# A change to a kernel

A Trainium2 kernel in raw Bass. Each change is traced through the code before it is run; then its result is given, and at the end why.

## The inputs

From the reference program:

~~~python
kernel_name = 'mk_prb_d1_jaxref_r8_58dbd1'
_drawn_inputs = setup_inputs
def setup_inputs(seed: int=0):
    np.random.seed(seed)
    _w = jnp.asarray
    def _L0_attn_setup():
        import jax, jax.numpy as jnp
        import numpy as np
        import math
        H = 16
        EPS = 1e-05
        key = jax.random.key(seed)
        ks = jax.random.split(key, 4)
        B, T, D = (2, 256, 128)
        s = 1.0 / math.sqrt(D)
        return {'x': jax.random.normal(ks[0], (B, T, D), dtype=jnp.float32), 'ln_g': jnp.ones((D,), jnp.float32), 'ln_b': jnp.zeros((D,), jnp.float32), 'Wq': jax.random.normal(ks[1], (D, D), jnp.float32) * s, 'bq': jnp.zeros((D,), jnp.float32), 'Wk': jax.random.normal(ks[2], (D, D), jnp.float32) * s, 'bk': jnp.zeros((D,), jnp.float32), 'Wv': jax.random.normal(ks[3], (D, D), jnp.float32) * s, 'bv': jnp.zeros((D,), jnp.float32)}
    _L0_attn_in = _L0_attn_setup()
    def _L0_ffn_setup():
        import jax, jax.numpy as jnp
        import numpy as np
        B, S, DIM = (2, 256, 128)
        HID = 256
        E, NSH, TOPK = (8, 2, 2)
        def _ffn(x, w1, w2, w3):
            return jax.nn.silu(x @ w1.T) * (x @ w3.T) @ w2.T
        key = jax.random.key(seed)
        ks = jax.random.split(key, 8)
        sc = 0.02
        return {'x': jax.random.normal(ks[0], (B, S, DIM), jnp.float32), 'router_w': jax.random.normal(ks[1], (E, DIM), jnp.float32) * sc, 'expert_bias': jnp.zeros((E,), jnp.float32), 'w1': jax.random.normal(ks[2], (E, HID, DIM), jnp.float32) * sc, 'w3': jax.random.normal(ks[3], (E, HID, DIM), jnp.float32) * sc, 'w2': jax.random.normal(ks[4], (E, DIM, HID), jnp.float32) * sc, 'sw1': jax.random.normal(ks[5], (NSH, HID, DIM), jnp.float32) * sc, 'sw3': jax.random.normal(ks[6], (NSH, HID, DIM), jnp.float32) * sc, 'sw2': jax.random.normal(ks[7], (NSH, DIM, HID), jnp.float32) * sc}
    _L0_ffn_in = _L0_ffn_setup()
    _d = {'L0_attn_x': _L0_attn_in['x'], 'L0_attn_ln_g': _L0_attn_in['ln_g'], 'L0_attn_ln_b': _L0_attn_in['ln_b'], 'L0_attn_Wq': _L0_attn_in['Wq'], 'L0_attn_bq': _L0_attn_in['bq'], 'L0_attn_Wk': _L0_attn_in['Wk'], 'L0_attn_bk': _L0_attn_in['bk'], 'L0_attn_Wv': _L0_attn_in['Wv'], 'L0_attn_bv': _L0_attn_in['bv'], 'L0_ffn_router_w': _L0_ffn_in['router_w'], 'L0_ffn_expert_bias': _L0_ffn_in['expert_bias'], 'L0_ffn_w1': _L0_ffn_in['w1'], 'L0_ffn_w3': _L0_ffn_in['w3'], 'L0_ffn_w2': _L0_ffn_in['w2'], 'L0_ffn_sw1': _L0_ffn_in['sw1'], 'L0_ffn_sw3': _L0_ffn_in['sw3'], 'L0_ffn_sw2': _L0_ffn_in['sw2']}
    _x0 = _d['L0_attn_x']
    _d['L0_attn_x'] = jax.random.normal(jax.random.fold_in(jax.random.key(seed), 1), (16, 512, 128), dtype=_x0.dtype)
    del _x0
    return _d
def setup_inputs(seed=0):
    import zlib
    import numpy as np
    out = dict(_drawn_inputs(seed))
    spreads = {'L0_attn_ln_g': (1.0, 0.6),
     'L0_attn_ln_b': (0.0, 0.391),
     'L0_attn_bq': (0.0, 2.0),
     'L0_attn_bk': (0.0, 2.0),
     'L0_attn_bv': (0.0, 0.401),
     'L0_ffn_expert_bias': (0.0, 0.8)}
    factors = {'L0_ffn_router_w': 8.0,
     'L0_ffn_w1': 8.0,
     'L0_ffn_w3': 8.0,
     'L0_ffn_w2': 8.0,
     'L0_ffn_sw1': 4.926,
     'L0_ffn_sw3': 4.899,
     'L0_ffn_sw2': 4.91}
    for name, (base, spread) in spreads.items():
        noise = np.random.default_rng([zlib.crc32(name.encode()), seed]).standard_normal(out[name].shape)
        drawn = base * np.exp(spread * noise) if base else spread * noise
        out[name] = jnp.asarray(drawn.astype(out[name].dtype))
    for name, factor in factors.items():
        out[name] = (out[name] * factor).astype(out[name].dtype)
    return out
~~~

## The kernel

This version passes the check below. Parts that the changes do not touch are left out, as marked.

~~~python
from contextlib import ExitStack
import concourse.bass as bass
from concourse import mybir
F32 = mybir.dt.float32
F32R = mybir.dt.float32r
U32 = mybir.dt.uint32
ALU = mybir.AluOpType
ACT = mybir.ActivationFunctionType
AX_X = mybir.AxisListType.X
P = 128
EPS = 1e-5
TERMS = 4
GROUP = 4
HI_SLOTS_Q = (0, 1)
LO_SLOT_Q = 2
HI_SLOTS_K = (0, 2)
LO_SLOT_K = 1
SHIFT_SLOT = 3
PROBS_RING = 4
TOP_K = 2
BANKS = 3
FAR_BELOW = -3.0e38
def prenorm_attention_moe(nc, x, vecs, wqkv, experts, router, router_bias, rank, tile_no, tri, ident_in, out):
    B, T, D = x.shape
    E = router.shape[1]
    NE = experts.shape[1]
    HID = experts.shape[2] // 3
    NB = T // P
    TB = B * NB
    HC = HID // P
    HEADS = 16
    DH = D // HEADS
    GROUPS = HEADS // GROUP
    SCALE = float(DH) ** -0.5
# ... lines 35 to 45 stand in the diff
        def keep(name, shape, dt):
            return outer.enter_context(nc.sbuf_tensor(name, shape, dt))
        ident = keep("ident", [P, P], F32)
        xn = keep("xn", [P, TB, D], F32)
        r2 = keep("r2", [P, TB], F32)
# ... lines 51 to 56 stand in the diff
        routed_block(nc, env)
        attention_block(nc, env)
def attention_block(nc, env):
    vecs, wqkv, out = (env[k] for k in ("vecs", "wqkv", "out"))
    B, T, D, NB, NE, HID, DH, HEADS, GROUPS, ROWS, G_ALL, SCALE = (
        env[k] for k in ("B", "T", "D", "NB", "NE", "HID", "DH", "HEADS", "GROUPS", "ROWS", "G_ALL", "SCALE"))
    routed_dram, base_dram, ident, xn_all, r2_all, picks, slots = (
        env[k] for k in ("routed_dram", "base_dram", "ident", "xn", "r2", "picks", "slots"))
    LAST_PREP = B - 2
    with ExitStack() as ctx:
        def sb(name, shape, dt):
            return ctx.enter_context(nc.sbuf_tensor(name, shape, dt))
        def sem(name):
            return ctx.enter_context(nc.semaphore(name))
# ... lines 71 to 75 left out
        xn = sb("xn_tile", [P, 2, NB, D], F32)
        xa = sb("xa", [P, NB, D], F32)
        r2 = sb("r2_tile", [P, NB], F32)
        slot = sb("slot_tile", [P, TOP_K, NB], U32)
        pick = sb("pick_tile", [P, TOP_K, NB], F32)
        routed = sb("routed", [P, TOP_K, NB, D], F32)
        base = sb("base", [P, 2, NB, D], F32)
        total = sb("total", [P, 2, NB, D], F32)
# ... lines 84 to 103 left out
        ps_out = ctx.enter_context(nc.psum_tensor("ps_out", [P, T], F32))
        ps_misc = ctx.enter_context(nc.psum_tensor("ps_misc", [P, T], F32))
# ... lines 106 to 133 left out
        TOTAL = TOP_K + 3
# ... lines 135 to 494 left out
        def _(dve):
# ... lines 496 to 510 left out
            def round_terms(kind, n, par):
                dve.wait_ge(misc_emptied, use_of(kind, n) + 1)
                src = {"q": qT, "k": kT}[kind]
                if kind == "q":
                    dst = q_terms[:, par, HI_SLOTS_Q[0]:HI_SLOTS_Q[1] + 1, :]
                else:
                    dst = k_terms[:, par, HI_SLOTS_K[0]:HI_SLOTS_K[1] + 1:2, :]
# ... lines 518 to 527 left out
            def finish_output(use, G, g, par, b_before=None):
# ... lines 529 to 536 left out
                dst = attn[:, par, :, g * GROUP * DH:(g + 1) * GROUP * DH].rearrange("p n (j d) -> p n j d", d=DH)
# ... lines 538 to 571 left out
            batches(dve, body)
            finish_output(misc_before(B - 1, GROUPS - 1) + 1, G_ALL - 1, GROUPS - 1, (B - 1) % 2)
def route_block(nc, env):
# ... lines 575 to 582 stand in the diff
    ROW = P // CHUNK
    with ExitStack() as ctx:
        def sb(name, shape, dt=F32):
            return ctx.enter_context(nc.sbuf_tensor(name, shape, dt))
        def sem(name):
# ... lines 588 to 615 stand in the diff
        cleared = sem("r_cleared")
        bn_done = sem("bn_done")
        moments_ready = sem("moments_ready")
# ... lines 619 to 621 left out
        xnT_ready = sem("xnT_ready")
        logitsT_done = sem("logitsT_done")
        logitsT_read = sem("logitsT_read")
# ... lines 625 to 638 stand in the diff
                sp.dma_start(xn[:, n * NB:(n + 1) * NB, :],
                             x[n].rearrange("(n p) d -> p n d", p=P)).then_inc(x_loaded[n], 16)
                if n == 1:
                    sp.dma_start(ident[:, :], ident_in).then_inc(params, 16)
                    sp.dma_start(w_router[:, :], router).then_inc(params, 16)
                    sp.dma_start(bias8[:, :], router_bias.partition_broadcast(P)).then_inc(params, 16)
                    sp.dma_start(rank8[:, :], rank.partition_broadcast(P)).then_inc(params, 16)
# ... lines 646 to 655 stand in the diff
            pool.memset(minus_half[:, :], -0.5).then_inc(consts, 1)
            pool.memset(zeros[:, :, :], 0.0).then_inc(consts, 1)
            pool.wait_ge(consts, 1)
            for c in range(CHUNKS):
# ... lines 660 to 663 left out
                pool.tensor_tensor(r2[:, t], coef[:, 5, t], minus_half[:, :], ALU.pow).then_inc(coef_step, 1)
        @block.tensor
        def _(pe):
            def logits(c):
# ... lines 668 to 682 left out
            for n in range(B):
                for part in normed:
                    pe.wait_ge(part, (n + 1) * NB // 2)
                if n >= 2:
                    pe.wait_ge(xnT_ready, n - 1)
                for t in range(NB):
                    mm = pe.transpose(ps_turn[:, n % 2, t * P:(t + 1) * P], xn[:, n * NB + t, :], ident[:, :])
                mm.then_inc(turned, 1)
# ... lines 691 to 702 stand in the diff
                act.wait_ge(coef_step, n // CHUNK * COEF + 3)
                for t in range(n * NB + NB // 2, (n + 1) * NB):
                    act.activation(xn[:, t, :], xn[:, t, :], ACT.Identity, bias=coef[:, 2, t:t + 1],
                                   scale=coef[:, 1, t:t + 1]).then_inc(normed[1], 1)
            def read_turned(n):
                act.wait_ge(turned, n + 1)
                if n >= 2 * CHUNK:
                    act.wait_ge(logitsT_done, n // CHUNK - 1)
                act.activation(xnT[:, n // CHUNK % 2, n % CHUNK, :], ps_turn[:, n % 2, :],
                               ACT.Copy).then_inc(xnT_ready, 1)
            for n in range(B + 1):
                if n < B:
# ... lines 715 to 725 stand in the diff
            def statistics(n):
                dve.wait_ge(x_loaded[n], 16)
                if n >= 2:
                    dve.wait_ge(moments_ready, (n - 1) * NB)
                for t in range(NB):
                    dve.bn_stats(bn[:, n % 2, t, :], xn[:, n * NB + t, :]).then_inc(bn_done, 1)
# ... lines 732 to 742 left out
            def coefficients(c):
                mean, var, ve, r, bias, vr, vrr, ve2 = parts(c)
                done = c * COEF
# ... lines 746 to 764 left out
            def read_logits(c):
                dve.wait_ge(logits_done, c + 1)
                src = ps_logits[:, :].rearrange("p (t j r) -> p j t r", t=NB, j=CHUNK)[:, :, :, 0:E]
                dst = logits_all[:, c * CB:(c + 1) * CB, :].rearrange("p (j t) e -> p j t e", j=CHUNK)
                bias = bias8[:, :].rearrange("p (o u e) -> p o u e", o=1, u=1).broadcast_to([P, CHUNK, NB, E])
                dve.tensor_tensor(dst, src, bias, ALU.add).then_inc(logits_read, 1)
            for c in range(CHUNKS + 2):
                for j in range(CHUNK):
# ... lines 773 to 776 left out
                    if 1 <= c <= CHUNKS:
# ... lines 778 to 780 left out
                        if j:
                            normalise(n - CHUNK)
                    if c >= 2 and j == 2:
                        read_logitsT(c - 2)
                    if c >= 2 and j == 3:
# ... lines 786 to 880 stand in the diff
    U = per_round * HC
    R = RING // U
    LAG = 4
    SPLIT = 2
    D_LAG = LAG // U
    W_RING = 4 if by_tile else 1
    assert LAG % U == 0 and RING % U == 0 and SPLIT <= U and (not by_tile or R == W_RING)
    with ExitStack() as ctx:
        def sb(label, shape, dt):
            return ctx.enter_context(nc.sbuf_tensor(f"{name}_{label}", shape, dt))
        def sem(label):
            return ctx.enter_context(nc.semaphore(f"{name}_{label}"))
        def ps(label, shape):
            return ctx.enter_context(nc.psum_tensor(f"{name}_{label}", shape, F32))
        w_raw = sb("w_raw", [P, 2, per_round, 3 * HID], F32)
        w = sb("w", [P, W_RING, 2, per_round, 3 * HID], F32R)
        xt = sb("xt", [P, 2, NB, D], F32)
# ... lines 898 to 901 left out
        p_hi = sb("p_hi", [P, RING, T], F32R)
        p_lo = sb("p_lo", [P, RING, T], F32R)
        res = sb("res", [P, 2, NB, D], F32)
        yT = sb("yT", [P, T], F32)
# ... lines 906 to 912 stand in the diff
        w_hi_ready = sem("w_hi_ready")
        w_lo_ready = sem("w_lo_ready")
        xt_loaded = [sem("xt_loaded0"), sem("xt_loaded1")]
# ... lines 916 to 926 left out
        yT_ready = sem("yT_ready")
        y_turned = sem("y_turned")
        y_ready = sem("y_ready")
        y_stored = [sem("y_stored0"), sem("y_stored1")]
        scattered = sem("scattered")
# ... lines 932 to 940 stand in the diff
                body(n, n % R)
        def exists(n):
            return not isinstance(n, int) or 0 <= n < rounds
        def later(n, k):
            return not isinstance(n, int) or n >= k
        def times(n, q, ring):
            return n // ring + 1 if isinstance(n, int) else (n - q % ring) // ring + 1
# ... lines 948 to 964 stand in the diff
                sp.dma_start(w_raw[:, 0], experts[:, E:NE, :]).then_inc(w_loaded[0], 16)
# ... lines 966 to 973 stand in the diff
                    load_weights(n + 2, (q + 2) % R)
# ... lines 975 to 980 stand in the diff
        def _(pool):
            def split_weights(n, q):
                pool.wait_ge(w_hi_ready, n + 1)
                pool.tensor_tensor(w[:, q % W_RING, 1], w_raw[:, q % 2], w[:, q % W_RING, 0].bitcast(F32),
                                   ALU.subtract).then_inc(w_lo_ready, 1)
            if by_tile:
                def body(n, q):
                    if exists(n + 1):
                        split_weights(n + 1, (q + 1) % R)
# ... lines 990 to 996 stand in the diff
                pe.wait_ge(xt_loaded[q % 2], times(n, q, 2) * 16)
                if later(n, 1):
# ... lines 999 to 1002 left out
            def turn_out(n):
                pe.wait_ge(yT_ready, n + 1)
# ... lines 1005 to 1009 left out
            def up(n, q, u):
# ... lines 1011 to 1018 left out
                for third, bank, ready in ((0, ps_h1[:, u % 2, :], h1_ready), (1, ps_h3[:, u % 2, :], h3_ready)):
# ... lines 1020 to 1023 left out
                    pe.matmul(bank, w_hi, x_hi[:, q % 2, :], start=True, stop=False)
                    pe.matmul(bank, w_hi, x_lo[:, q % 2, :], start=False, stop=False)
                    pe.matmul(bank, w_lo, x_hi[:, q % 2, :], start=False, stop=True).then_inc(ready, 1)
# ... lines 1027 to 1037 stand in the diff
            def body(n, q):
                for u in range(U):
                    if exists(n):
                        up(n, q, u)
                    if u == 0 and exists(n + 1):
                        turn_in(n + 1, (q + 1) % R)
                    if u == U - 1 and exists(n - 1 - D_LAG):
# ... lines 1045 to 1050 stand in the diff
            def round_x(n, q):
                act.wait_ge(x_turned, n + 1)
                if later(n, 2):
                    act.wait_ge(h3_ready, (n - 1) * U)
                act.activation(x_hi[:, q % 2, :], ps_in[:, :], ACT.Copy).then_inc(x_hi_ready, 1)
            def round_weights(n, q):
                act.wait_ge(w_loaded[q % 2], times(n, q, 2) * 16)
                if later(n, W_RING):
                    act.wait_ge(down_done, (n - (W_RING - 1)) * U)
                act.activation(w[:, q % W_RING, 0], w_raw[:, q % 2], ACT.Copy).then_inc(w_hi_ready, 1)
            def silu(n, q, u):
                N = n * U + u
                act.wait_ge(h1_ready, N + 1)
                if not (isinstance(N, int) and N < RING):
                    act.wait_ge(prod_ready, N - (RING - 1))
                act.activation(gate[:, (q * U + u) % RING, :], ps_h1[:, u % 2, :], ACT.Silu).then_inc(gate_ready, 1)
            def round_product(N, r):
                act.wait_ge(prod_ready, N + 1)
                if not (isinstance(N, int) and N < RING):
                    act.wait_ge(down_done, N - (RING - 1))
                act.activation(p_hi[:, r, :], prod[:, r, :], ACT.Copy).then_inc(p_hi_ready, 1)
            def read_y(n, q):
# ... lines 1073 to 1088 stand in the diff
                        round_product(N, (q * U + u - SPLIT) % RING)
# ... lines 1090 to 1095 stand in the diff
                dve.wait_ge(x_hi_ready, n + 1)
                dve.tensor_tensor(x_lo[:, q % 2, :], ps_in[:, :], x_hi[:, q % 2, :].bitcast(F32),
                                  ALU.subtract).then_inc(x_lo_ready, 1)
# ... lines 1099 to 1112 left out
            def finish(n, q):
# ... lines 1114 to 1116 left out
                src = ps_out[:, :].rearrange("p (n d) -> p n d", d=D)
# ... lines 1118 to 1120 left out
                else:
                    dve.tensor_copy(y_out[:, q % 2], src).then_inc(y_ready, 1)
            def body(n, q):
                for u in range(U):
                    if exists(n):
                        multiply(n, q, u)
                    if u == 0 and exists(n + 1):
                        split_x(n + 1, (q + 1) % R)
                    N = n * U + (u - SPLIT)
                    if not isinstance(n, int) or 0 <= N < rounds * U:
# ... lines 1131 to 1137 stand in the diff
    from concourse.bass_utils import run_bass_kernel_spmd as run
    a = {k.replace("L0_attn_", "a_").replace("L0_ffn_", "f_"): np.asarray(v) for k, v in inputs.items()}
    x = np.ascontiguousarray(a["a_x"])
    D = x.shape[2]
# ... lines 1142 to 1170 left out
~~~

## The check

Each version is built for the chip and then run in the instruction-level simulator with its race detector on. The run must end, and the outputs must be finite and agree with the reference within bounds. A version can fail by a data race, a semaphore race, a deadlock, NaN or inf, wrong values, a read of memory that it has not written, or a refusal by the build. The simulator fills memory that was never written with NaN and refuses most reads of bytes that still belong to an earlier tile.

## Change 1, to the kernel above

~~~diff
--- before.py
+++ after.py
@@ -35,11 +35,14 @@
     ROWS = DH * TERMS
     G_ALL = B * GROUPS
     TILES = (TOP_K * B * T + E * (T - 1)) // T
+    SPARE = TILES - TOP_K * B
+    REGION = B * T + T
+    SLOTS = E * REGION + SPARE * T
     assert D == P and ROWS * GROUP == P and T == 512 and B % 2 == 0 and GROUPS == 4 and NB == 4
     assert tile_no.shape[0] >= TILES >= B
     def scratch(name, shape):
         return nc.dram_tensor(name, shape, F32, kind="Internal").ap()
-    slots_dram = scratch("slots_dram", [TILES * T, D])
+    slots_dram = scratch("slots_dram", [SLOTS, D])
     routed_dram = scratch("routed_dram", [TILES * T, D])
     base_dram = scratch("base_dram", [B, P, NB, D])
     with ExitStack() as outer:
@@ -51,6 +54,13 @@
         picks = [keep(f"pick{k}", [P, TB], F32) for k in range(TOP_K)]
         slots = [keep(f"slot{k}", [P, TB], U32) for k in range(TOP_K)]
         tile_expert = keep("tile_expert", [P, TILES], U32)
+        tile_slot = keep("tile_slot", [P, TILES], U32)
+        logits = keep("logits", [P, TB, E], F32)
+        rank8 = keep("rank8", [P, E], F32)
+        numbers = keep("numbers", [P, TILES], F32)
+        before = keep("before", [P, P], F32)
+        ones = keep("ones", [P, P], F32)
+        zeros = keep("zeros", [P, NB, D], F32)
         env = locals()
         route_block(nc, env)
         shared_block(nc, env)
@@ -575,8 +585,9 @@
     x, router, router_bias, rank, tile_no, tri, ident_in = (
         env[k] for k in ("x", "router", "router_bias", "rank", "tile_no", "tri", "ident_in"))
     B, T, D, NB, TB, E, TILES = (env[k] for k in ("B", "T", "D", "NB", "TB", "E", "TILES"))
-    slots_dram, ident, xn, r2, picks, slots, tile_expert = (
-        env[k] for k in ("slots_dram", "ident", "xn", "r2", "picks", "slots", "tile_expert"))
+    slots_dram, ident, xn, r2, logits_all, rank8, numbers, before, ones, zeros, SPARE, SLOTS = (
+        env[k] for k in ("slots_dram", "ident", "xn", "r2", "logits", "rank8", "numbers", "before", "ones", "zeros",
+                         "SPARE", "SLOTS"))
     CHUNK = 4
     CHUNKS = B // CHUNK
     CB = CHUNK * NB
@@ -588,28 +599,15 @@
             return ctx.enter_context(nc.semaphore(name))
         w_router = sb("w_router", [P, E])
         bias8 = sb("bias8", [P, E])
-        rank8 = sb("rank8", [P, E])
-        numbers = sb("numbers", [P, TILES])
-        before = sb("before", [P, P])
-        ones = sb("ones", [P, P])
-        zeros = sb("zeros", [P, NB, D])
         minus_half = sb("minus_half", [P, CB])
         bn = sb("bn", [P, 2, NB, 6])
         moments = sb("moments", [P, TB, 2])
         coef = sb("coef", [P, 6, TB])
         xnT = sb("xnT", [P, 2, CHUNK, T])
         logitsT = sb("logitsT", [P, T])
-        wide_tiles = [sb(f"wide{n}", [P, TB, E]) for n in range(16)]
-        token_tiles = [sb(f"token{n}", [P, TB]) for n in range(9)]
-        expert_tiles = [sb(f"per_expert{n}", [P, E]) for n in range(5)]
-        more_than = sb("more_than", [P, E, B])
-        past = sb("past", [P, TILES, E])
-        expert_no = sb("expert_no", [P, TILES])
         ps_turn = ctx.enter_context(nc.psum_tensor("ps_turn", [P, 2, T], F32))
         ps_logitsT = ctx.enter_context(nc.psum_tensor("ps_logitsT", [P, T], F32))
         ps_logits = ctx.enter_context(nc.psum_tensor("ps_logits", [P, T], F32))
-        ps_within = ctx.enter_context(nc.psum_tensor("ps_within", [P, TB, E], F32))
-        ps_counts = ctx.enter_context(nc.psum_tensor("ps_counts", [P, TB, E], F32))
         params = sem("r_params")
         x_loaded = [sem(f"r_x_loaded{n}") for n in range(B)]
         consts = sem("r_consts")
@@ -625,14 +623,9 @@
         logits_done = sem("logits_done")
         logits_read = sem("logits_read")
         zeroed = sem("zeroed")
-        step = sem("r_step")
-        exp_ready = sem("r_exp_ready")
-        counted = sem("counted")
         block = ctx.enter_context(nc.Block())
         PARAMS = 6
         COEF = 7
-        STEP_DIFF = 11
-        STEP_PICKED = 13
         @block.sync
         def _(sp):
             for n in range(B):
@@ -646,10 +639,11 @@
                     sp.dma_start(numbers[:, :], tile_no[0:TILES].partition_broadcast(P)).then_inc(params, 16)
                     sp.dma_start(before[:, :], tri).then_inc(params, 16)
             sp.wait_ge(consts, 2)
-            for i in range(TILES):
-                sp.dma_start(slots_dram[i * T:(i + 1) * T].rearrange("(p n) d -> p n d", p=P),
+            for i in range(SPARE):
+                first = SLOTS - (SPARE - i) * T
+                sp.dma_start(slots_dram[first:first + T].rearrange("(p n) d -> p n d", p=P),
                              zeros[:, :, :]).then_inc(zeroed, 16)
-            sp.wait_ge(zeroed, 16 * TILES)
+            sp.wait_ge(zeroed, 16 * SPARE)
         @block.gpsimd
         def _(pool):
             pool.memset(ones[:, :], 1.0)
@@ -691,12 +685,6 @@
                 if n and n % CHUNK == 0:
                     logits(n // CHUNK - 1)
             logits(CHUNKS - 1)
-            pe.wait_ge(consts, 1)
-            pe.wait_ge(step, STEP_PICKED)
-            flat = wide_tiles[10][:, :, :].rearrange("p t e -> p (t e)")
-            pe.matmul(ps_within[:, :, :].rearrange("p t e -> p (t e)"), before[:, :], flat, start=True, stop=True)
-            pe.matmul(ps_counts[:, :, :].rearrange("p t e -> p (t e)"), ones[:, :], flat,
-                      start=True, stop=True).then_inc(counted, 1)
         @block.scalar
         def _(act):
             def normalise(n):
@@ -715,11 +703,8 @@
                     normalise(n)
                 if n:
                     read_turned(n - 1)
-            act.wait_ge(step, STEP_DIFF)
-            act.activation(token_tiles[5][:, :], token_tiles[4][:, :], ACT.Exp).then_inc(exp_ready, 1)
         @block.vector
         def _(dve):
-            logits_all = wide_tiles[0]
             dve.memset(ps_logitsT[:, :], 0.0).then_inc(cleared, 1)
             dve.wait_ge(cleared, 1)
             dve.wait_ge(params, 16 * PARAMS)
@@ -786,95 +771,242 @@
                         read_logits(c - 2)
                 if c < CHUNKS:
                     variance(c)
-            def by_token(v):
-                return v.rearrange("p (t o) -> p t o", o=1).broadcast_to([P, v.shape[1], E])
-            def by_expert(v, n=TB):
-                return v.rearrange("p (o e) -> p o e", o=1).broadcast_to([P, n, E])
-            (logits, eq1, key1, sel1, rest, eq2, key2, sel2, slot1, slot2, both, upto, earlier, place,
-             place_all, _) = (v[:, :, :] for v in wide_tiles)
-            m1, k1, m2, k2, diff, e, total, s1, s2 = (v[:, :] for v in token_tiles)
-            count, tiles, tiles_upto, tiles_before, first = (v[:, :] for v in expert_tiles)
-            w1, w2 = (v[:, :] for v in picks)
-            dve.wait_ge(consts, 1)
-            dve.wait_ge(logits_read, CHUNKS)
-            scan = dve.tensor_tensor_scan
-            one = ones[:, 0:TB]
-            steps = [
-                lambda: dve.tensor_reduce(m1, logits, AX_X, ALU.max),
-                lambda: dve.tensor_tensor(eq1, logits, by_token(m1), ALU.is_equal),
-                lambda: dve.tensor_tensor(key1, eq1, by_expert(rank8[:, :]), ALU.mult),
-                lambda: dve.tensor_reduce(k1, key1, AX_X, ALU.max),
-                lambda: dve.tensor_tensor(sel1, key1, by_token(k1), ALU.is_equal),
-                lambda: dve.scalar_tensor_tensor(out=rest, in0=sel1, scalar=FAR_BELOW, in1=logits,
-                                                 op0=ALU.mult, op1=ALU.add),
-                lambda: dve.tensor_reduce(m2, rest, AX_X, ALU.max),
-                lambda: dve.tensor_tensor(eq2, rest, by_token(m2), ALU.is_equal),
-                lambda: dve.tensor_tensor(key2, eq2, by_expert(rank8[:, :]), ALU.mult),
-                lambda: dve.tensor_reduce(k2, key2, AX_X, ALU.max),
-                lambda: dve.tensor_tensor(diff, m2, m1, ALU.subtract),
-                lambda: dve.tensor_tensor(sel2, key2, by_token(k2), ALU.is_equal),
-                lambda: dve.tensor_tensor(both, sel1, sel2, ALU.add),
-                lambda: dve.tensor_scalar(total, e, 1.0, None, ALU.add),
-                lambda: dve.reciprocal(w1, total),
-                lambda: dve.tensor_tensor(w2, e, w1, ALU.mult),
-            ]
-            steps += [lambda e_=e_: scan(upto[:, :, e_], one, ps_counts[:, :, e_], 0.0, ALU.mult, ALU.add)
-                      for e_ in range(E)]
-            steps += [
-                lambda: dve.tensor_scalar(count, upto[:, TB - 1, :], 1.0 / T, None, ALU.mult),
-                lambda: dve.tensor_tensor(more_than[:, :, :],
-                                          count.rearrange("p (e o) -> p e o", o=1).broadcast_to([P, E, B]),
-                                          numbers[:, 0:B].rearrange("p (o n) -> p o n", o=1).broadcast_to([P, E, B]),
-                                          ALU.is_gt),
-                lambda: dve.tensor_reduce(tiles, more_than[:, :, :], AX_X, ALU.add),
-                lambda: scan(tiles_upto, ones[:, 0:E], tiles, 0.0, ALU.mult, ALU.add),
-                lambda: dve.tensor_tensor(tiles_before, tiles_upto, tiles, ALU.subtract),
-                lambda: dve.tensor_scalar(first, tiles_before, float(T), None, ALU.mult),
-                lambda: dve.tensor_tensor(earlier, upto, ps_counts[:, :, :], ALU.subtract),
-                lambda: dve.tensor_tensor(place, earlier, ps_within[:, :, :], ALU.add),
-                lambda: dve.tensor_tensor(place_all, place, by_expert(first), ALU.add),
-                lambda: dve.tensor_tensor(slot1, place_all, sel1, ALU.mult),
-                lambda: dve.tensor_tensor(slot2, place_all, sel2, ALU.mult),
-                lambda: dve.tensor_reduce(s1, slot1, AX_X, ALU.add),
-                lambda: dve.tensor_reduce(s2, slot2, AX_X, ALU.add),
-                lambda: dve.tensor_copy(slots[0][:, :], s1),
-                lambda: dve.tensor_copy(slots[1][:, :], s2),
-                lambda: dve.tensor_tensor(past[:, :, :], by_expert(tiles_upto, TILES),
-                                          by_token(numbers[:, :]), ALU.is_le),
-                lambda: dve.tensor_reduce(expert_no[:, :], past[:, :, :], AX_X, ALU.add),
-                lambda: dve.tensor_scalar(tile_expert[:, :], expert_no[:, :], float(E - 1), None, ALU.min),
-            ]
-            for n, do in enumerate(steps):
-                if n == STEP_PICKED:
-                    dve.wait_ge(exp_ready, 1)
-                if n == STEP_PICKED + 3:
-                    dve.wait_ge(counted, 1)
-                do().then_inc(step, 1)
-                dve.wait_ge(step, n + 1)
 def shared_block(nc, env):
-    B, E = env["B"], env["E"]
-    x, xn, base_dram, slots_dram, slots, TB = (env[k] for k in ("x", "xn", "base_dram", "slots_dram", "slots", "TB"))
-    def scatter(pool, scattered):
-        for t in range(TB):
-            for k in range(TOP_K):
-                pool.indirect_dma_start(slots_dram, bass.IndirectOffsetOnAxis(ap=slots[k][:, t:t + 1], axis=0),
-                                        xn[:, t, :], None).then_inc(scattered, 16)
-        pool.wait_ge(scattered, 16 * TOP_K * TB)
-    NB = env["NB"]
-    def tokens(n):
-        return xn[:, bass.ds(n * NB, NB), :]
-    def residual(n):
-        src = x[n] if isinstance(n, int) else x[bass.ds(n, 1)].rearrange("o t d -> (o t) d")
-        return src.rearrange("(n p) d -> p n d", p=P)
-    def result(n):
-        return base_dram[n] if isinstance(n, int) else base_dram[bass.ds(n, 1)].rearrange("o p n d -> (o p) n d")
-    feed_forward(nc, env, "s", B, 2, tokens, result, residual=residual, meanwhile=scatter)
+    B, T, D, NB, TB, E, TILES, REGION = (env[k] for k in ("B", "T", "D", "NB", "TB", "E", "TILES", "REGION"))
+    (x, xn, base_dram, slots_dram, rows_out, picks, tile_expert, tile_slot, logits, rank8, numbers, before, ones,
+     zeros) = (env[k] for k in ("x", "xn", "base_dram", "slots_dram", "slots", "picks", "tile_expert", "tile_slot",
+                                "logits", "rank8", "numbers", "before", "ones", "zeros"))
+    CHUNK = 4
+    CHUNKS = B // CHUNK
+    CB = CHUNK * NB
+    PARTS = 8
+    STEPS = 20 + E
+    BOTH, COUNTED = 12, 13 + E
+    UNITS = 2 * env["HC"]
+    PICK_ROUNDS = CHUNKS * PARTS // UNITS
+    TABLE = CHUNKS * STEPS
+    with ExitStack() as ctx:
+        def sb(name, shape, dt=F32):
+            return ctx.enter_context(nc.sbuf_tensor(name, shape, dt))
+        def sem(name):
+            return ctx.enter_context(nc.semaphore(name))
+        eq1, key1, sel1, rest, eq2, key2, sel2, both, upto, earlier, place, slot1, slot2 = (
+            sb(name, [P, TB, E]) for name in ("eq1", "key1", "sel1", "rest", "eq2", "key2", "sel2", "both", "upto",
+                                              "earlier", "place", "in_slot1", "in_slot2"))
+        m1, k1, m2, k2, diff, e_diff, total, slot_no1, slot_no2 = (sb(name, [P, TB]) for name in (
+            "m1", "k1", "m2", "k2", "diff", "e_diff", "total_weight", "slot_no1", "slot_no2"))
+        region, count, tiles, tiles_upto, slots_over, moved_by = (sb(name, [P, E]) for name in (
+            "region", "count", "tiles", "tiles_upto", "slots_over", "moved_by"))
+        slots = [sb(f"slot_in{k}", [P, TB], U32) for k in range(TOP_K)]
+        moved = [sb(f"moved{k}", [P, TB]) for k in range(TOP_K)]
+        first_free = sb("first_free", [P, E], U32)
+        more_than = sb("more_than", [P, E, B])
+        past = sb("past", [P, TILES, E])
+        past_slots = sb("past_slots", [P, TILES, E])
+        expert_no = sb("expert_no", [P, TILES])
+        shift_of = sb("shift_of", [P, TILES])
+        ps_place = ctx.enter_context(nc.psum_tensor("ps_place", [P, T], F32))
+        step = sem("pick_step")
+        region_ready = sem("region_ready")
+        placed = sem("placed")
+        exp_ready = sem("pick_exp_ready")
+        weight_step = sem("weight_step")
+        tails_cleared = sem("tails_cleared")
+        totals = ps_place[:, CB * E:CB * E + E]
+        def chunk_of(v, c):
+            return v[:, c * CB:(c + 1) * CB]
+        def by_token(v):
+            return v.rearrange("p (t o) -> p t o", o=1).broadcast_to([P, v.shape[1], E])
+        def by_expert(v, n):
+            return v.rearrange("p (o e) -> p o e", o=1).broadcast_to([P, n, E])
+        def begin_vector(dve):
+            dve.tensor_scalar(region[:, :], rank8[:, :], float(-REGION), float(E * REGION),
+                              ALU.mult, ALU.add).then_inc(region_ready, 1)
+        def pick(dve, c, part):
+            at = c * STEPS
+            lg, q1, y1, s1, rs, q2, y2, s2, bo, up, ea, pl, o1, o2 = (chunk_of(v, c) for v in (
+                logits, eq1, key1, sel1, rest, eq2, key2, sel2, both, upto, earlier, place, slot1, slot2))
+            a1, b1, a2, b2, df = (chunk_of(v, c) for v in (m1, k1, m2, k2, diff))
+            rank = by_expert(rank8[:, :], CB)
+            if part == 0:
+                if c:
+                    dve.wait_ge(step, at)
+                dve.tensor_reduce(a1, lg, AX_X, ALU.max).then_inc(step, 1)
+                dve.wait_ge(step, at + 1)
+                dve.tensor_tensor(q1, lg, by_token(a1), ALU.is_equal).then_inc(step, 1)
+                dve.wait_ge(step, at + 2)
+                dve.tensor_tensor(y1, q1, rank, ALU.mult).then_inc(step, 1)
+            elif part == 1:
+                dve.wait_ge(step, at + 3)
+                dve.tensor_reduce(b1, y1, AX_X, ALU.max).then_inc(step, 1)
+                dve.wait_ge(step, at + 4)
+                dve.tensor_tensor(s1, y1, by_token(b1), ALU.is_equal).then_inc(step, 1)
+                dve.wait_ge(step, at + 5)
+                dve.scalar_tensor_tensor(out=rs, in0=s1, scalar=FAR_BELOW, in1=lg,
+                                         op0=ALU.mult, op1=ALU.add).then_inc(step, 1)
+            elif part == 2:
+                dve.wait_ge(step, at + 6)
+                dve.tensor_reduce(a2, rs, AX_X, ALU.max).then_inc(step, 1)
+                dve.wait_ge(step, at + 7)
+                dve.tensor_tensor(q2, rs, by_token(a2), ALU.is_equal).then_inc(step, 1)
+                dve.wait_ge(step, at + 8)
+                dve.tensor_tensor(y2, q2, rank, ALU.mult).then_inc(step, 1)
+            elif part == 3:
+                dve.wait_ge(step, at + 9)
+                dve.tensor_reduce(b2, y2, AX_X, ALU.max).then_inc(step, 1)
+                dve.wait_ge(step, at + 10)
+                dve.tensor_tensor(s2, y2, by_token(b2), ALU.is_equal).then_inc(step, 1)
+                dve.wait_ge(step, at + 11)
+                dve.tensor_tensor(bo, s1, s2, ALU.add).then_inc(step, 1)
+            elif part == 4:
+                dve.wait_ge(step, at + BOTH)
+                for e in range(E):
+                    start = upto[:, c * CB - 1, e:e + 1] if c else 0.0
+                    dve.tensor_tensor_scan(up[:, :, e], ones[:, 0:CB], bo[:, :, e], start,
+                                           ALU.mult, ALU.add).then_inc(step, 1)
+                dve.wait_ge(step, at + (BOTH + E))
+                dve.tensor_tensor(ea, up, bo, ALU.subtract).then_inc(step, 1)
+            elif part == 6:
+                dve.wait_ge(placed, c + 1)
+                dve.wait_ge(region_ready, 1)
+                dve.tensor_tensor(pl, ps_place[:, 0:CB * E].rearrange("p (t e) -> p t e", e=E),
+                                  by_expert(region[:, :], CB), ALU.add).then_inc(step, 1)
+                dve.wait_ge(step, at + (COUNTED + 1))
+                dve.tensor_tensor(o1, pl, s1, ALU.mult).then_inc(step, 1)
+                dve.tensor_tensor(o2, pl, s2, ALU.mult).then_inc(step, 1)
+            elif part == 7:
+                dve.wait_ge(step, at + (COUNTED + 3))
+                dve.tensor_reduce(chunk_of(slot_no1, c), o1, AX_X, ALU.add).then_inc(step, 1)
+                dve.tensor_reduce(chunk_of(slot_no2, c), o2, AX_X, ALU.add).then_inc(step, 1)
+                dve.wait_ge(step, at + (COUNTED + 5))
+                dve.tensor_copy(chunk_of(slots[0], c), chunk_of(slot_no1, c)).then_inc(step, 1)
+                dve.tensor_copy(chunk_of(slots[1], c), chunk_of(slot_no2, c)).then_inc(step, 1)
+        def table(dve, part):
+            at = TABLE
+            if part == 0:
+                dve.wait_ge(placed, CHUNKS + 1)
+                dve.tensor_scalar(count[:, :], totals, 1.0 / T, None, ALU.mult).then_inc(step, 1)
+                dve.tensor_tensor(first_free[:, :], totals, region[:, :], ALU.add).then_inc(step, 1)
+                dve.wait_ge(step, at + 2)
+                dve.tensor_tensor(more_than[:, :, :],
+                                  count[:, :].rearrange("p (e o) -> p e o", o=1).broadcast_to([P, E, B]),
+                                  numbers[:, 0:B].rearrange("p (o n) -> p o n", o=1).broadcast_to([P, E, B]),
+                                  ALU.is_gt).then_inc(step, 1)
+                dve.wait_ge(step, at + 3)
+                dve.tensor_reduce(tiles[:, :], more_than[:, :, :], AX_X, ALU.add).then_inc(step, 1)
+            elif part == 1:
+                dve.wait_ge(step, at + 4)
+                dve.tensor_tensor_scan(tiles_upto[:, :], ones[:, 0:E], tiles[:, :], 0.0,
+                                       ALU.mult, ALU.add).then_inc(step, 1)
+                dve.tensor_scalar(slots_over[:, :], tiles[:, :], float(-T), float(REGION),
+                                  ALU.mult, ALU.add).then_inc(step, 1)
+                dve.wait_ge(step, at + 6)
+                dve.tensor_tensor(past[:, :, :], by_expert(tiles_upto[:, :], TILES), by_token(numbers[:, :]),
+                                  ALU.is_le).then_inc(step, 1)
+            elif part == 2:
+                dve.wait_ge(step, at + 7)
+                dve.tensor_reduce(expert_no[:, :], past[:, :, :], AX_X, ALU.add).then_inc(step, 1)
+                dve.tensor_tensor(past_slots[:, :, :], past[:, :, :], by_expert(slots_over[:, :], TILES),
+                                  ALU.mult).then_inc(step, 1)
+                dve.wait_ge(step, at + 9)
+                dve.tensor_reduce(shift_of[:, :], past_slots[:, :, :], AX_X, ALU.add).then_inc(step, 1)
+            elif part == 3:
+                dve.wait_ge(step, at + 10)
+                dve.tensor_scalar(tile_expert[:, :], expert_no[:, :], float(E - 1), None, ALU.min).then_inc(step, 1)
+                dve.scalar_tensor_tensor(out=tile_slot[:, :], in0=numbers[:, :], scalar=float(T), in1=shift_of[:, :],
+                                         op0=ALU.mult, op1=ALU.add).then_inc(step, 1)
+                dve.tensor_tensor(diff[:, :], m2[:, :], m1[:, :], ALU.subtract).then_inc(step, 1)
+        def rows_of_outputs(dve, part):
+            at = TABLE + 13
+            if part == 0:
+                dve.wait_ge(step, at)
+                dve.scalar_tensor_tensor(out=moved_by[:, :], in0=tiles_upto[:, :], scalar=float(T), in1=slots_over[:, :],
+                                         op0=ALU.mult, op1=ALU.add).then_inc(step, 1)
+                dve.wait_ge(step, at + 1)
+                dve.tensor_tensor(moved_by[:, :], moved_by[:, :], region[:, :], ALU.subtract).then_inc(step, 1)
+            elif part == 1:
+                dve.wait_ge(step, at + 2)
+                dve.tensor_tensor(slot1[:, :, :], sel1[:, :, :], by_expert(moved_by[:, :], TB), ALU.mult).then_inc(step, 1)
+                dve.tensor_tensor(slot2[:, :, :], sel2[:, :, :], by_expert(moved_by[:, :], TB), ALU.mult).then_inc(step, 1)
+            elif part == 2:
+                for k, products in enumerate((slot1, slot2)):
+                    dve.wait_ge(step, at + 3 + k)
+                    dve.tensor_reduce(moved[k][:, :], products[:, :, :], AX_X, ALU.add).then_inc(step, 1)
+            elif part == 3:
+                for k, slot_no in enumerate((slot_no1, slot_no2)):
+                    dve.wait_ge(step, at + 5 + k)
+                    dve.scalar_tensor_tensor(out=rows_out[k][:, :], in0=moved[k][:, :], scalar=float(-REGION),
+                                             in1=slot_no[:, :], op0=ALU.add, op1=ALU.add).then_inc(step, 1)
+        def while_vector(dve, n, u):
+            if isinstance(n, int) and 0 <= n < PICK_ROUNDS:
+                pick(dve, (n * UNITS + u) // PARTS, (n * UNITS + u) % PARTS)
+            if isinstance(n, int) and n >= B - 2:
+                part = (n - (B - 2)) * UNITS + u - 1
+                if 0 <= part < 4:
+                    table(dve, part)
+                elif 4 <= part < 8:
+                    rows_of_outputs(dve, part - 4)
+        def while_tensor(pe, n, u):
+            if not isinstance(n, int):
+                return
+            if 0 <= n < PICK_ROUNDS and (n * UNITS + u) % PARTS == 5:
+                c = (n * UNITS + u) // PARTS
+                pe.wait_ge(step, c * STEPS + COUNTED)
+                flat = ps_place[:, 0:CB * E]
+                pe.matmul(flat, before[:, :], chunk_of(both, c).rearrange("p t e -> p (t e)"), start=True, stop=False)
+                pe.matmul(flat, ones[:, :], chunk_of(earlier, c).rearrange("p t e -> p (t e)"),
+                          start=False, stop=True).then_inc(placed, 1)
+            if n == B - 2 and u == 0:
+                pe.wait_ge(step, TABLE)
+                pe.matmul(totals, ones[:, :], upto[:, TB - 1, :], start=True, stop=True).then_inc(placed, 1)
+        def scatter(pool, scattered):
+            for c in range(CHUNKS):
+                pool.wait_ge(step, (c + 1) * STEPS)
+                for t in range(c * CB, (c + 1) * CB):
+                    for k in range(TOP_K):
+                        pool.indirect_dma_start(slots_dram,
+                                                bass.IndirectOffsetOnAxis(ap=slots[k][:, t:t + 1], axis=0),
+                                                xn[:, t, :], None).then_inc(scattered, 16)
+            pool.wait_ge(scattered, 16 * TOP_K * TB)
+        def end_sync(sp):
+            sp.wait_ge(step, TABLE + 2)
+            for e in range(E):
+                row = sp.value_load(first_free[0:1, e:e + 1], min_val=0, max_val=E * REGION - T)
+                sp.dma_start(slots_dram[bass.ds(row, T)].rearrange("(p n) d -> p n d", p=P),
+                             zeros[:, :, :]).then_inc(tails_cleared, 16)
+            sp.wait_ge(tails_cleared, 16 * E)
+        def end_scalar(act):
+            act.wait_ge(step, TABLE + 13)
+            act.activation(e_diff[:, :], diff[:, :], ACT.Exp).then_inc(exp_ready, 1)
+        def end_vector(dve):
+            dve.wait_ge(exp_ready, 1)
+            dve.tensor_scalar(total[:, :], e_diff[:, :], 1.0, None, ALU.add).then_inc(weight_step, 1)
+            dve.wait_ge(weight_step, 1)
+            dve.reciprocal(picks[0][:, :], total[:, :]).then_inc(weight_step, 1)
+            dve.wait_ge(weight_step, 2)
+            dve.tensor_tensor(picks[1][:, :], e_diff[:, :], picks[0][:, :], ALU.mult).then_inc(weight_step, 1)
+        def tokens(sp, n):
+            return xn[:, bass.ds(n * NB, NB), :]
+        def residual(n):
+            src = x[n] if isinstance(n, int) else x[bass.ds(n, 1)].rearrange("o t d -> (o t) d")
+            return src.rearrange("(n p) d -> p n d", p=P)
+        def result(sp, n):
+            return base_dram[n] if isinstance(n, int) else base_dram[bass.ds(n, 1)].rearrange("o p n d -> (o p) n d")
+        feed_forward(nc, env, "s", B, 2, tokens, result, residual=residual, lead=PICK_ROUNDS,
+                     meanwhile={"vector": while_vector, "tensor": while_tensor, "gpsimd": scatter,
+                                "begin_vector": begin_vector, "end_sync": end_sync, "end_scalar": end_scalar,
+                                "end_vector": end_vector})
 def routed_block(nc, env):
-    slots_dram, routed_dram, T = (env[k] for k in ("slots_dram", "routed_dram", "T"))
-    def rows(dram):
-        return lambda n: dram[bass.ds(n * T, T)].rearrange("(n p) d -> p n d", p=P)
-    feed_forward(nc, env, "t", env["TILES"], 1, rows(slots_dram), rows(routed_dram), by_tile=True)
-def feed_forward(nc, env, name, rounds, per_round, tokens, result, residual=None, meanwhile=None, by_tile=False):
+    slots_dram, routed_dram, T, tile_slot, SLOTS = (
+        env[k] for k in ("slots_dram", "routed_dram", "T", "tile_slot", "SLOTS"))
+    def tokens(sp, n):
+        first = sp.value_load(tile_slot[0:1, bass.ds(n, 1)], min_val=0, max_val=SLOTS - T)
+        return slots_dram[bass.ds(first, T)].rearrange("(n p) d -> p n d", p=P)
+    def result(sp, n):
+        return routed_dram[bass.ds(n * T, T)].rearrange("(n p) d -> p n d", p=P)
+    feed_forward(nc, env, "t", env["TILES"], 1, tokens, result, by_tile=True)
+def feed_forward(nc, env, name, rounds, per_round, tokens, result, residual=None, meanwhile=None, by_tile=False,
+                 lead=None):
     T, D, NB, E, NE, HID, HC = (env[k] for k in ("T", "D", "NB", "E", "NE", "HID", "HC"))
     experts, ident, tile_expert = (env[k] for k in ("experts", "ident", "tile_expert"))
     RING = 8
@@ -906,7 +1038,8 @@
         y_out = sb("y_out", [P, 2, NB, D], F32)
         ps_h1 = ps("ps_h1", [P, 2, T])
         ps_h3 = ps("ps_h3", [P, 2, T])
-        ps_y = ps("ps_y", [P, 2, T])
+        Y_BANKS = 1 if meanwhile else 2
+        ps_y = ps("ps_y", [P, Y_BANKS, T])
         ps_in = ps("ps_in", [P, T])
         ps_out = ps("ps_out", [P, T])
         w_loaded = [sem("w_loaded0"), sem("w_loaded1")]
@@ -932,9 +1065,10 @@
         block = ctx.enter_context(nc.Block())
         def each_round(eng, body, first=-1):
             last = rounds - R - rounds % R
-            for n in range(first, 2 * R):
+            peeled = lead or 2 * R
+            for n in range(first, peeled):
                 body(n, n % R)
-            with eng.Fori(2, last // R) as turn:
+            with eng.Fori(peeled // R, last // R) as turn:
                 for q in range(R):
                     body(turn * R + q, q)
             for n in range(last, rounds + D_LAG + 2):
@@ -948,17 +1082,18 @@
         @block.sync
         def _(sp):
             def load_tokens(n, q):
+                src = tokens(sp, n)
                 if later(n, 2):
                     sp.wait_ge(x_turned, n - 1)
-                sp.dma_start(xt[:, q % 2], tokens(n)).then_inc(xt_loaded[q % 2], 16)
+                sp.dma_start(xt[:, q % 2], src).then_inc(xt_loaded[q % 2], 16)
             def load_residual(n, q):
                 if later(n, 2):
                     sp.wait_ge(y_ready, n - 1)
                 sp.dma_start(res[:, q % 2], residual(n)).then_inc(res_loaded[q % 2], 16)
             def load_weights(n, q):
+                e = sp.value_load(tile_expert[0:1, bass.ds(n, 1)], min_val=0, max_val=E - 1)
                 if later(n, 2):
                     sp.wait_ge(w_lo_ready, n - 1)
-                e = sp.value_load(tile_expert[0:1, bass.ds(n, 1)], min_val=0, max_val=E - 1)
                 sp.dma_start(w_raw[:, q % 2, 0], experts[:, bass.ds(e, 1), :].rearrange("p o c -> p (o c)")
                              ).then_inc(w_loaded[q % 2], 16)
             if not by_tile:
@@ -966,8 +1101,9 @@
             def body(n, q):
                 done = n - 2 - D_LAG
                 if exists(done):
+                    dst = result(sp, done)
                     sp.wait_ge(y_ready, done + 1)
-                    sp.dma_start(result(done), y_out[:, (q - D_LAG) % 2]).then_inc(y_stored[(q - D_LAG) % 2], 16)
+                    sp.dma_start(dst, y_out[:, (q - D_LAG) % 2]).then_inc(y_stored[(q - D_LAG) % 2], 16)
                 if exists(n + 2):
                     load_tokens(n + 2, (q + 2) % R)
                 if by_tile and exists(n + 2):
@@ -975,6 +1111,8 @@
                 if residual and exists(n - D_LAG):
                     load_residual(n - D_LAG, (q - D_LAG) % R)
             each_round(sp, body, -2)
+            if meanwhile:
+                meanwhile["end_sync"](sp)
             for k, stored in enumerate(y_stored):
                 sp.wait_ge(stored, 16 * ((rounds + 1 - k) // 2))
         @block.gpsimd
@@ -990,7 +1128,7 @@
                 each_round(pool, body)
             else:
                 split_weights(0, 0)
-                meanwhile(pool, scattered)
+                meanwhile["gpsimd"](pool, scattered)
         @block.tensor
         def _(pe):
             def turn_in(n, q):
@@ -1027,11 +1165,11 @@
             def down(n, q, u):
                 e, hc = u // HC, u % HC
                 pe.wait_ge(p_lo_ready, n * U + (u + 1))
-                if u == 0 and later(n, 2):
-                    pe.wait_ge(yT_ready, n - 1)
+                if u == 0 and later(n, Y_BANKS):
+                    pe.wait_ge(yT_ready, n + 1 - Y_BANKS)
                 cols = slice(2 * HID + hc * P, 2 * HID + (hc + 1) * P)
                 w_hi, w_lo = (w[:, q % W_RING, k, e, cols] for k in range(2))
-                bank, r = ps_y[:, q % 2, :], (q * U + u) % RING
+                bank, r = ps_y[:, q % Y_BANKS, :], (q * U + u) % RING
                 pe.matmul(bank, w_hi, p_hi[:, r, :], start=(u == 0), stop=False)
                 pe.matmul(bank, w_hi, p_lo[:, r, :], start=False, stop=False)
                 pe.matmul(bank, w_lo, p_hi[:, r, :], start=False, stop=(u == U - 1)).then_inc(down_done, 1)
@@ -1045,6 +1183,8 @@
                         turn_out(n - 1 - D_LAG)
                     if exists(n - D_LAG):
                         down(n - D_LAG, (q - D_LAG) % R, u)
+                    if meanwhile:
+                        meanwhile["tensor"](pe, n, u)
             each_round(pe, body)
         @block.scalar
         def _(act):
@@ -1073,16 +1213,18 @@
                 act.wait_ge(down_done, n * U + U)
                 if later(n, 1):
                     act.wait_ge(y_turned, n)
-                act.activation(yT[:, :], ps_y[:, q % 2, :], ACT.Copy).then_inc(yT_ready, 1)
+                act.activation(yT[:, :], ps_y[:, q % Y_BANKS, :], ACT.Copy).then_inc(yT_ready, 1)
             def body(n, q):
                 for u in range(U):
+                    if u == 0 and Y_BANKS == 1 and exists(n - 1 - D_LAG):
+                        read_y(n - 1 - D_LAG, (q - 1 - D_LAG) % R)
                     if exists(n):
                         silu(n, q, u)
                     if u == 0 and by_tile and exists(n + 1):
                         round_weights(n + 1, (q + 1) % R)
                     if u == 0 and exists(n + 1):
                         round_x(n + 1, (q + 1) % R)
-                    if u == 0 and exists(n - 1 - D_LAG):
+                    if u == 0 and Y_BANKS == 2 and exists(n - 1 - D_LAG):
                         read_y(n - 1 - D_LAG, (q - 1 - D_LAG) % R)
                     N = n * U + (u - SPLIT)
                     if not isinstance(n, int) or 0 <= N < rounds * U:
@@ -1090,6 +1232,8 @@
             if not by_tile:
                 round_weights(0, 0)
             each_round(act, body)
+            if meanwhile:
+                meanwhile["end_scalar"](act)
         @block.vector
         def _(dve):
             def split_x(n, q):
@@ -1131,7 +1275,13 @@
                         split_product(N, (q * U + u - SPLIT) % RING)
                     if u == U - 1 and exists(n - 1 - D_LAG):
                         finish(n - 1 - D_LAG, (q - 1 - D_LAG) % R)
+                    if meanwhile:
+                        meanwhile["vector"](dve, n, u)
+            if meanwhile:
+                meanwhile["begin_vector"](dve)
             each_round(dve, body)
+            if meanwhile:
+                meanwhile["end_vector"](dve)
 def kernel(**inputs):
     import numpy as np
     import concourse.bacc as bacc
~~~

### Trace

1. The hunks in order.
- Top level: `SPARE`, `REGION` and `SLOTS`; `slots_dram` grows to `SLOTS` rows.
- Kept tensors: `tile_slot` is new; `logits`, `rank8`, `numbers`, `before`, `ones`, `zeros` move to outer scope.
- `route_block`: routing buffers, `ps_within`, `ps_counts`, `step`, `exp_ready` and `counted` go; zeroing covers only the last `SPARE` tiles; the PE, ACT and DVE tails are removed.
- `shared_block`: routing runs in chunks inside the rounds, with `ps_place`, `step`, `region_ready`, `placed`, `exp_ready`, `weight_step`, `tails_cleared`.
- `routed_block`: the token address comes from `tile_slot`.
- `feed_forward`: `lead`, `Y_BANKS`, hooks, an earlier `read_y`, and loads of values before waits.

2. Constants. B=16, T=512, E=8, D=128, HID=256, HC=2, TB=64. TILES=(16384+4088)//512=39. SPARE=7, REGION=8704, SLOTS=69632+3584=73216. CHUNKS=4, CB=16, STEPS=28, COUNTED=21, TABLE=112. In the shared block U=4, R=2, D_LAG=1, so PICK_ROUNDS=32//4=8.

3. Loop cover. Shared: peeled n up to 7, `Fori(4, 7)` gives n=8..13, then 14..18. `while_vector` needs integers at 0..7 and from 14: both are peeled. Routed: `lead` is None, peeled=8, last=32, `Fori(2, 8)` as before. No round is skipped.

4. Step counts. Parts 0 to 3 add 3 each: 12=`BOTH`. Part 4 adds 8 scans and one subtract: 21=`COUNTED`. Part 6 adds 3 (24), part 7 adds 4 (28). Each consumer waits on its producer: scans on at+12, `ea` on at+20, products on at+22, reductions on at+24, copies on at+26. The carry `upto[:, c * CB - 1, e:e + 1]` comes from the previous chunk, which `wait_ge(step, at + BOTH)` covers. The Trainium skill says a Vector instruction's own order does not make a read after write safe; these waits supply that. Only DVE increments `step`, so no other increment can meet a wait.

5. Table counts. Part 0 ends at 4, part 1 at 7, part 2 at 10, part 3 at 13. `past_slots` needs `slots_over` (6) and `past` (7): the wait is 7. `rows_of_outputs` starts at TABLE+13: moved_by 1 and 2, products 3 and 4, reductions 5 and 6, rows 7 and 8; its waits match. It overwrites `slot1` and `slot2`, whose chunk readers ended before 112. `region` in `first_free` was already waited for in part 6. Closed.

6. Is the placement arithmetic the same? `before` times `both` counts earlier partitions in the same column; `ones` times `earlier` counts all partitions in earlier columns. That is the old `earlier + ps_within`. `region` = REGION·(E−rank); with the tie rule's ranks 8..1 it is e·REGION. The rank values come from omitted host code. All numbers stay under 2^24, so fp32 is exact.

7. Tile addresses. For tile i of expert x: i·512 + sum over earlier experts of (8704 − 512·tiles) = x·8704 + (i − tiles_before)·512. Past all experts it is 69632+(i−total)·512; total is at least 32, so the offset is at most 6·512 and first is 72704 = `SLOTS - T`, the `max_val`. Output rows: `moved_by` = tiles_before·512+REGION−region; minus REGION, plus region+place, gives tiles_before·512+place. This equals the old slot, so attention gathers the right rows.

8. Are all read rows of `slots_dram` written? An expert's tiles read count rounded up to 512 rows; the first count rows are scattered, and `end_sync` zeroes 512 rows from `first_free`. The spare area's 7 tiles are zeroed in the route block at SLOTS−(7−i)·512. The greatest `first_free` is 7·8704+8192=69120=`E * REGION - T`. No gap.

9. Do the tail clears race with the scatter? SP writes [region+count, region+count+512), Pool writes below region+count, and nothing orders them. The rows are disjoint, and the clear ends at or before region+REGION. A detector that took the indirect write as covering the whole tensor would complain; the printed lines do not show one, and the passing scatters are themselves in flight together. By addresses there is no conflict. Both queues are waited to full count: `16 * TOP_K * TB` and `16 * E`.

10. Scatter against slot writes. Pool waits `(c + 1) * STEPS`; the offsets of chunk c are written by step 28(c+1), and chunk c+1 writes other columns. `xn` is only read in this block.

11. `ps_place`. PE waits `c * STEPS + COUNTED` before writing; DVE read the previous chunk at count (c−1)·28+22, which is lower. DVE reads after `placed` c+1. The totals matmul waits 112 and takes columns 128..135; its `start=True` clears the bank's bits but not data, per the Trainium skill's PSUM page, and no group is open there. DVE's part 0 waits `placed` 5. The `pl` instruction has one PSUM input. No bank conflict.

12. Can PE and DVE block each other? PE at n=1, u=1 waits step 21, given by DVE's part 4 at n=1, u=0. That DVE position needs h1/h3 of unit 4, which PE issued at u=0. DVE's part 6 at n=1, u=2 first needs unit 6, which PE produces at n=1, u=2, after the matmul at u=1. PE's up at u=2 reuses the unit 4 bank, already consumed. At n=14 PE waits 112, finished at n=7. No cycle.

13. One `ps_y` bank. `down(m)` at u=0 waits `yT_ready` m, that is `read_y(m-1)`, now first in ACT's round m+1. It needs `down_done` 4m, issued by PE in round m at u=3, and `y_turned` m−1, from `turn_out(m-2)` in round m, u=3. PE reaches both before waiting. `finish` order on DVE is unchanged. For m=0 `later(0, 1)` is false. Banks: 2+2+1+1+1+1=8, which fits. The routed block keeps two banks and waits n−1 as before.

14. SBUF. Kept 40180 bytes, routing 33496, and feed-forward about 112640 with the omitted x, gate and product buffers taken as sized by use: about 182 KiB against 208. The attention block gains 5464 bytes of kept tensors; its total cannot be formed because its lines are omitted. A name clash there with `ones` or `zeros` cannot be excluded either.

15. Reads moved across blocks. `rank8`, `numbers` and `before` land before DVE's `params` wait; `ones` precedes the `consts` increment waited on by Pool and, through 2, SP. Is the last `logits` chunk safe without the removed `logits_read` wait? Its reader is DVE at n=6, past the end of the route block and long chains of waits on later DVE work. The last `picks[1]` and `rows_out[1]` writes are read by attention after the entire routed block. These rest on the block end, as `xn` does between its ACT writer and the Pool scatter.

16. Hooks at the end. ACT waits TABLE+13 (`diff`), `exp_ready` feeds DVE, and `weight_step` orders the add, reciprocal and product. U32 outputs from arithmetic repeat the form of the old `tile_expert`. The early `value_load`s read tables finished in the previous block.

17. Weighing. No fault follows from the printed lines. The riskiest new access is the SP tail clear beside the indirect scatter, closed by `first_free` = totals + region, which keeps the rows apart. What remains open is the detector's granularity for indirect writes, the attention block's space and names, and the pointer initial value of the scan. The forecast is a pass.

Verdict before the run: it passes the check (chance of passing: 77 in 100).

### Result

The version passed the check.

## Why change 1 passed

A near version deadlocked:

~~~text
DeadlockException: Deadlock detected!
simulate(): machine quiescent with 15 timeline(s) still parked — deadlock:
  The program has branches, so an instruction said to be still to come may never run.
  Core 0: DVE is stuck at I-3157 (TensorScalarPtr, kernel.py:886): placed (Sem133) is 4 and must be >= 5. Everything found on this core that adds to it has run; PE I-1789 (Matmult, kernel.py:930) is the last in program order.
  Core 0: SP is stuck at I-819 (DMACopy, kernel.py:1079): s_y_ready (Sem157) is 12 and must be >= 13. DVE I-3197 (TensorTensor, kernel.py:1237) would add 1, but comes 23 instructions after I-3157, where DVE is stuck; 3 more instructions would add to it.
[cut]
~~~

From that version to this one (the hunks that bear on the fault; 5 others are left out):

~~~diff
--- before.py
+++ after.py
@@ -915,9 +917,34 @@
                                          op0=ALU.mult, op1=ALU.add).then_inc(step, 1)
                 dve.tensor_tensor(diff[:, :], m2[:, :], m1[:, :], ALU.subtract).then_inc(step, 1)
+        def rows_of_outputs(dve, part):
+            at = TABLE + 13
+            if part == 0:
+                dve.wait_ge(step, at)
+                dve.scalar_tensor_tensor(out=moved_by[:, :], in0=tiles_upto[:, :], scalar=float(T), in1=slots_over[:, :],
+                                         op0=ALU.mult, op1=ALU.add).then_inc(step, 1)
+                dve.wait_ge(step, at + 1)
+                dve.tensor_tensor(moved_by[:, :], moved_by[:, :], region[:, :], ALU.subtract).then_inc(step, 1)
+            elif part == 1:
+                dve.wait_ge(step, at + 2)
+                dve.tensor_tensor(slot1[:, :, :], sel1[:, :, :], by_expert(moved_by[:, :], TB), ALU.mult).then_inc(step, 1)
+                dve.tensor_tensor(slot2[:, :, :], sel2[:, :, :], by_expert(moved_by[:, :], TB), ALU.mult).then_inc(step, 1)
+            elif part == 2:
+                for k, products in enumerate((slot1, slot2)):
+                    dve.wait_ge(step, at + 3 + k)
+                    dve.tensor_reduce(moved[k][:, :], products[:, :, :], AX_X, ALU.add).then_inc(step, 1)
+            elif part == 3:
+                for k, slot_no in enumerate((slot_no1, slot_no2)):
+                    dve.wait_ge(step, at + 5 + k)
+                    dve.scalar_tensor_tensor(out=rows_out[k][:, :], in0=moved[k][:, :], scalar=float(-REGION),
+                                             in1=slot_no[:, :], op0=ALU.add, op1=ALU.add).then_inc(step, 1)
         def while_vector(dve, n, u):
             if isinstance(n, int) and 0 <= n < PICK_ROUNDS:
                 pick(dve, (n * UNITS + u) // PARTS, (n * UNITS + u) % PARTS)
-            if isinstance(n, int) and n == B - 2:
-                table(dve, u)
+            if isinstance(n, int) and n >= B - 2:
+                part = (n - (B - 2)) * UNITS + u - 1
+                if 0 <= part < 4:
+                    table(dve, part)
+                elif 4 <= part < 8:
+                    rows_of_outputs(dve, part - 4)
         def while_tensor(pe, n, u):
             if not isinstance(n, int):
@@ -930,5 +957,5 @@
                 pe.matmul(flat, ones[:, :], chunk_of(earlier, c).rearrange("p t e -> p (t e)"),
                           start=False, stop=True).then_inc(placed, 1)
-            if n == B - 3 and u == UNITS - 1:
+            if n == B - 2 and u == 0:
                 pe.wait_ge(step, TABLE)
                 pe.matmul(totals, ones[:, :], upto[:, TB - 1, :], start=True, stop=True).then_inc(placed, 1)
~~~

The place most easily broken is the fifth add to `placed`, the totals matmul. `table` part 0 waits `placed, CHUNKS + 1`, which is 5, and the chunk matmuls supply 4. In the shared block `last` = 16−2−0 = 14, so rounds 8 to 13 run in `eng.Fori(peeled // R, last // R)`, where `n` is not an int, and `while_tensor` returns at `if not isinstance(n, int)`. Rounds 14 to 18 are Python ints. The line `if n == B - 2 and u == 0:` names round 14, so the matmul is emitted.

The near version had `if n == B - 3 and u == UNITS - 1:`, round 13, inside the loop, so the matmul was never built. The message fits: DVE I-3157 has `placed` at 4 and needs 5, and everything found that adds to it had run. SP's `s_y_ready` wait (12, needs 13) follows, since the DVE add comes 23 instructions after the stuck one.

PE now waits `TABLE` = 112, reached in DVE's round 7. DVE's table starts at u=1 of round 14, one unit after PE's hook. The rule, that a hook keyed on an int round needs a peeled round, comes from the code.

On a chip. No chip run of this version is shown, and a pass in the simulator leaves that open.

The trace in hindsight. The forecast was right. Step 3 decided most of it, with peeled rounds 0 to 7 and 14 to 18, but it applied the test to `while_vector` alone. Step 12 placed the totals matmul at n=14 and found its wait met, and step 11 noted the wait for 5. That `while_tensor` emits at round 14 was left to be inferred. Step 17 ranked the SP clear as the main risk, not this one.

The pass settles, for this build and simulator, the detector on the scatter beside the clears, the attention block's space and names, and the scan's pointer start. Steps 6, 14 and 15 leaned on omitted host code, omitted buffers and the block end.

To carry over. When work is hooked onto numbered rounds of a partly peeled loop behind an `isinstance(n, int)` test, compute the loop's bounds and check that each engine's hook names a peeled round, then count the increments against the largest wait.
